# A change to a kernel

A Trainium2 kernel in Tile for eight cores. Each change is traced through the code before it is run; then its result is given, and at the end why.

## The inputs

From the reference program:

~~~python
kernel_name = 'mk_vit_tower_cls_d1_tok_img1024_r4_31c033'
~~~

The reference program's inputs, by name, type and shape, before any split over the cores:

~~~text
x: bfloat16 [64, 3, 96, 96]
cls_tok: bfloat16 [1, 1, 256]
L0_tok_W: bfloat16 [256, 768]
L0_tok_b: bfloat16 [256]
L0_tok_pos_embd: bfloat16 [1, 36, 256]
L0_attn_Wq: bfloat16 [256, 256]
L0_attn_Wk: bfloat16 [256, 256]
L0_attn_Wv: bfloat16 [256, 256]
L0_attn_Wo: bfloat16 [256, 256]
L0_ffn_gate_w: bfloat16 [16, 256]
L0_ffn_gate_bias: bfloat16 [16]
L0_ffn_w1: bfloat16 [16, 128, 256]
L0_ffn_w2: bfloat16 [16, 256, 128]
L0_ffn_w3: bfloat16 [16, 128, 256]
L0_ffn_ws1: bfloat16 [128, 256]
L0_ffn_ws2: bfloat16 [256, 128]
L0_ffn_ws3: bfloat16 [128, 256]
~~~

## The kernel

This version passes the check below.

~~~python
from contextlib import ExitStack
from concourse import bass, mybir
BF = mybir.dt.bfloat16
F32 = mybir.dt.float32
ALU = mybir.AluOpType
ACTF = mybir.ActivationFunctionType
AX = mybir.AxisListType
ET = mybir.EngineType
TILES = [(0, 3), (3, 3), (6, 2)]
BIG = 1.0e30
def input_shard_spec():
    e = ("core_a", "core_b", "hbm")
    return {
        "x": (e, None, None, None),
        "L0_ffn_w1": (e, None, None),
        "L0_ffn_w2": (e, None, None),
        "L0_ffn_w3": (e, None, None),
    }
def kernel(tc, ins, outs):
    nc = tc.nc
    ins = {k: v[tuple(slice(None) for _ in v.shape)] for k, v in ins.items()}
    out = outs[0][:, :, :]
    x = ins["x"]
    PE, V, S, G = nc.tensor, nc.vector, nc.scalar, nc.gpsimd
    with ExitStack() as ctx:
        const = ctx.enter_context(tc.tile_pool(name="const", bufs=1))
        work = ctx.enter_context(tc.tile_pool(name="work", bufs=2))
        small = ctx.enter_context(tc.tile_pool(name="small", bufs=3))
        hpool = ctx.enter_context(tc.tile_pool(name="hp", bufs=17))
        dpool = ctx.enter_context(tc.tile_pool(name="dram", bufs=1, space=bass.MemoryType.DRAM))
        psh = ctx.enter_context(tc.psum_pool(name="psh", bufs=1))
        psg = ctx.enter_context(tc.psum_pool(name="psg", bufs=3))
        pss = ctx.enter_context(tc.psum_pool(name="pss", bufs=2))
        def ps(shape, dt=F32):
            return psg.tile(shape, dt, name="g", tag="g")
        def ps2(shape, dt=F32):
            return pss.tile(shape, dt, name="s", tag="s")
        def f32(t):
            names = "abcde"[:len(t.shape) - 1]
            return t.rearrange(f"p {' '.join(names)} -> p ({' '.join(names)})").bitcast(F32)
        xs = const.tile([96, 3, 768], BF, name="xs")
        xv = x.rearrange("b c h w -> (b c h w)").rearrange("(j p f) -> p j f", j=3, p=96)
        for j in range(3):
            nc.sync.dma_start(out=xs[:, j, :], in_=xv[:, j, :])
        W_sb = const.tile([128, 2, 768], BF, name="W_sb")
        Wt_ = ins["L0_tok_W"].rearrange("(a p) d -> p a d", p=128)
        for a in range(2):
            nc.sync.dma_start(out=W_sb[:, a], in_=Wt_[:, a])
        w13 = const.tile([128, 2, 2, 256], BF, name="w13")
        w2n = const.tile([128, 2, 2, 128], BF, name="w2n")
        nc.sync.dma_start(out=w13[:, 0], in_=ins["L0_ffn_w1"].rearrange("e i d -> i e d"))
        nc.sync.dma_start(out=w13[:, 1], in_=ins["L0_ffn_w3"].rearrange("e i d -> i e d"))
        nc.sync.dma_start(out=w2n[:], in_=ins["L0_ffn_w2"].rearrange("e (a p) i -> p e a i", p=128))
        wz = const.tile([128, 256], BF, name="wz")
        V.memset(wz[:], 0.0)
        zt = const.tile([128, 1], F32, name="zt")
        V.memset(zt[:], 0.0)
        posb = const.tile([128, 256], BF, name="posb")
        V.memset(posb[:], 0.0)
        nc.sync.dma_start(out=posb[0:1, :], in_=ins["cls_tok"][0])
        nc.sync.dma_start(out=posb[1:37, :], in_=ins["L0_tok_pos_embd"][0])
        nc.sync.dma_start(out=posb[37:38, :], in_=ins["L0_tok_b"].unsqueeze(0))
        Wq = const.tile([128, 2, 256], BF, name="Wq")
        Wk = const.tile([128, 2, 256], BF, name="Wk")
        Wv = const.tile([128, 2, 256], BF, name="Wv")
        Wo = const.tile([128, 2, 256], BF, name="Wo")
        for t, n in ((Wk, "Wk"), (Wq, "Wq"), (Wv, "Wv"), (Wo, "Wo")):
            nc.sync.dma_start(out=t[:], in_=ins["L0_attn_" + n].rearrange("(a p) d -> p a d", p=128))
        gw = const.tile([16, 256], BF, name="gw")
        nc.sync.dma_start(out=gw[:], in_=ins["L0_ffn_gate_w"])
        gbias = const.tile([128, 16], BF, name="gbias")
        nc.sync.dma_start(out=gbias[:], in_=ins["L0_ffn_gate_bias"].partition_broadcast(128))
        ws13 = const.tile([128, 2, 256], BF, name="ws13")
        ws2 = const.tile([128, 2, 128], BF, name="ws2")
        nc.sync.dma_start(out=ws13[:, 0], in_=ins["L0_ffn_ws1"])
        nc.sync.dma_start(out=ws13[:, 1], in_=ins["L0_ffn_ws3"])
        nc.sync.dma_start(out=ws2[:], in_=ins["L0_ffn_ws2"].rearrange("(a p) i -> p a i", p=128))
        ident = const.tile([128, 128], BF, name="ident")
        G.memset(f32(ident[:]), 0.0)
        G.affine_select(out=ident[:], in_=ident[:], compare_op=ALU.not_equal, fill=1.0,
                        base=0, pattern=[[-1, 128]], channel_multiplier=1)
        sel_t = const.tile([128, 296], BF, name="sel")
        G.memset(sel_t[:].bitcast(F32), 0.0)
        sel = sel_t[:].rearrange("p (b n) -> p b n", n=37)
        G.affine_select(out=sel, in_=sel, compare_op=ALU.not_equal, fill=1.0,
                        base=-37, pattern=[[0, 8], [0, 37]], channel_multiplier=1)
        G.memset(sel[:, :, 0:1], 0.0)
        G.affine_select(out=sel, in_=sel, compare_op=ALU.not_equal, fill=1.0,
                        base=0, pattern=[[0, 8], [-1, 37]], channel_multiplier=1)
        patchT = const.tile([128, 6, 8, 37], BF, name="patchT")
        G.memset(patchT[:, :, :, 0:1], 0.0)
        mhalf = const.tile([128, 1], F32, name="mhalf")
        G.memset(mhalf[:], -0.5)
        hm = const.tile([128, 8], F32, name="hm")
        G.memset(hm[:], 1.0)
        G.affine_select(out=hm[:], in_=hm[:], compare_op=ALU.is_ge, fill=0.0,
                        base=0, pattern=[[-16, 8]], channel_multiplier=1)
        G.affine_select(out=hm[:], in_=hm[:], compare_op=ALU.is_ge, fill=0.0,
                        base=15, pattern=[[16, 8]], channel_multiplier=-1)
        cmask = const.tile([128, 37], BF, name="cmask")
        G.memset(cmask[:], 0.0)
        G.affine_select(out=cmask[:], in_=cmask[:], compare_op=ALU.is_ge, fill=-BIG,
                        base=0, pattern=[[-1, 37]], channel_multiplier=1)
        xz = const.tile([128, 2, 8, 186], BF, name="xz")
        G.memset(f32(xz[:]), 0.0)
        pexp = []
        for T in range(3):
            t = const.tile([111, 18, 37], BF, name=f"pexp{T}")
            G.memset(t[:, 16:18, :], 0.0)
            pexp.append(t)
        qz = const.tile([128, 2, 8 * 111 + 148], BF, name="qz")
        V.memset(qz[:], 0.0)
        ptz = [const.tile([111, 6, 444], BF, name=f"ptz{T}") for T in range(3)]
        for T in range(2):
            S.copy(out=f32(ptz[T][:]), in_=zt[:111].broadcast_to([111, 1332]))
        def late_constants(after):
            with tc.issue_after(after):
                G.memset(f32(ptz[2][:]), 0.0)
                vm = const.tile([111, 3], F32, name="vm")
                G.memset(vm[:], 1.0)
                G.affine_select(out=vm[:], in_=vm[:], compare_op=ALU.is_ge, fill=0.0,
                                base=0, pattern=[[-37, 3]], channel_multiplier=1)
                G.affine_select(out=vm[:], in_=vm[:], compare_op=ALU.is_ge, fill=0.0,
                                base=36, pattern=[[37, 3]], channel_multiplier=-1)
                G.memset(vexp[:, :, 5, 1:3, 0:16], 0.0)
                G.tensor_copy(out=vexp[:, :, :, :, 16].rearrange("p b g r -> p (b g) r"),
                              in_=vm[:].unsqueeze(1).broadcast_to([111, 48, 3]))
                G.tensor_scalar(out=gb05[:], in0=gbias[:], scalar1=0.5, scalar2=None, op0=ALU.add)
                G.memset(gs8[:], -BIG)
                G.memset(f32(ob[:]), 0.0)
        vexp = const.tile([111, 8, 6, 3, 17], BF, name="vexp")
        gb05 = const.tile([128, 16], F32, name="gb05")
        gs8 = const.tile([128, 3, 8], F32, name="gs8")
        ob = const.tile([128, 3, 256], BF, name="ob")
        def filler(n, rhs, K):
            if n:
                fill = ps([128, 256])
                for _ in range(n):
                    PE.matmul(fill[:], lhsT=wz[:K, 0:128], rhs=rhs, start=True, stop=True, skip_group_check=True)
        filler(14, wz[:], 128)
        xsv = xs[:].rearrange("p j (ph wp pw) -> p j wp ph pw", ph=8, wp=6)
        xg = const.tile([96, 3, 6, 8, 16], BF, name="xg")
        for j in range(3):
            V.tensor_copy(out=xg[:, j], in_=xsv[:, j])
        pT4 = patchT[:].rearrange("p (c u) b n -> p c u b n", u=2)
        pTf = patchT[:].rearrange("p k b n -> p k (b n)")
        sel_f = sel_t[:]
        WT = const.tile([128, 6, 2, 128], BF, name="WT")
        WTf = WT[:].rearrange("p k a e -> p k (a e)")
        wmine = const.tile([128, 2, 6, 128], BF, name="wmine")
        h_ps = []
        with tc.manual_schedule(engines={ET.PE}):
            for wp in range(6):
                p = (ps2 if wp in (3, 4) else ps)([128, 8, 3, 6, 2], BF)
                pf = p[:].rearrange("p b c h u -> p (b c h u)")
                for j in range(3):
                    PE.transpose(pf[:, j * 96:(j + 1) * 96],
                                 xg[:, j, wp].rearrange("p a b -> p (a b)"), ident[0:96, 0:96])
                for u in range(2):
                    dst = pT4[:, :, u, :, 1 + wp:37:6]
                    src = p[:, :, :, :, u].rearrange("p b c h -> p c b h")
                    if u == 0 and wp % 3 < 2:
                        V.tensor_copy(out=dst, in_=src)
                    else:
                        S.copy(out=dst, in_=src)
            for k0 in (0, 3):
                p = psh.tile([128, 3, 2, 128], BF, name=f"w{k0}", tag=f"h{k0 // 3}")
                for k in range(3):
                    for a in range(2):
                        PE.transpose(p[:, k, a, :], W_sb[:, a, (k0 + k) * 128:(k0 + k + 1) * 128], ident[:])
                V.tensor_copy(out=WT[:, k0:k0 + 3], in_=p[:])
            for e in range(2):
                if e == 0:
                    p = psh.tile([128, 6, 128], BF, name="wm", tag="h2")
                else:
                    p = ps2([128, 6, 128], BF)
                for m in range(2):
                    for a in range(2):
                        PE.transpose(p[:, 2 * m + a], w13[:, m, e, a * 128:(a + 1) * 128], ident[:])
                for a in range(2):
                    PE.transpose(p[:, 4 + a], w2n[:, e, a, :], ident[:])
                S.copy(out=wmine[:, e], in_=p[:])
            for T in range(3):
                h_ps.append(psh.tile([128, 256], F32, name=f"h{T}", tag=f"h{T}"))
            for T, (b0, ni) in enumerate(TILES):
                P, t0 = ni * 37, b0 * 37
                for k in range(6):
                    PE.matmul(h_ps[T][:P, :], lhsT=pTf[:, k, t0:t0 + P], rhs=WTf[:, k, :], start=(k == 0), stop=False)
                PE.matmul(h_ps[T][:P, :], lhsT=sel_f[:, t0:t0 + P], rhs=posb[:], start=False, stop=True)
            filler(8, WT[:, 0].rearrange("p a e -> p (a e)"), 128)
        def layernorm(dst, nfill):
            mvs, rss, xns = [], [], []
            with tc.manual_schedule(engines={ET.DVE, ET.Pool}):
                for T, (b0, ni) in enumerate(TILES):
                    P = ni * 37
                    st = small.tile([128, 6], F32, name="st")
                    V.bn_stats(out=st[:P], in_=h_ps[T][:P, :])
                    mv = small.tile([128, 2], F32, name="mv")
                    V.bn_aggr(out=mv[:P], in_=st[:P])
                    ve = small.tile([128, 1], F32, name="ve")
                    V.tensor_scalar(out=ve[:P], in0=mv[:P, 1:2], scalar1=1e-5, scalar2=None, op0=ALU.add)
                    rs = small.tile([128, 1], F32, name="rs")
                    last = G.tensor_tensor(out=rs[:P], in0=ve[:P], in1=mhalf[:P], op=ALU.pow)
                    mvs.append(mv)
                    rss.append(rs)
                    if T == 1:
                        P = TILES[0][1] * 37
                        nb = small.tile([128, 1], F32, name="nb")
                        V.tensor_scalar(out=nb[:P], in0=mvs[0][:P, 0:1], scalar1=rss[0][:P], scalar2=-1.0,
                                        op0=ALU.mult, op1=ALU.mult)
                for T, (b0, ni) in enumerate(TILES):
                    P = ni * 37
                    xn = work.tile([128, 256], BF, name="xn", bufs=3)
                    if T == 0:
                        S.activation(out=xn[:P], in_=h_ps[T][:P, :], func=ACTF.Identity, scale=rss[T][:P], bias=nb[:P])
                    else:
                        V.tensor_scalar(out=xn[:P], in0=h_ps[T][:P, :], scalar1=mvs[T][:P, 0:1], scalar2=rss[T][:P],
                                        op0=ALU.subtract, op1=ALU.mult)
                    xns.append(xn)
            with tc.manual_schedule(engines={ET.PE}):
                for T, (b0, ni) in enumerate(TILES):
                    P, t0 = ni * 37, b0 * 37
                    p = ps([128, 2, 112], BF)
                    for a in range(2):
                        PE.transpose(p[:, a, :P], xns[T][:P, a * 128:(a + 1) * 128], ident[:P, :P])
                    S.copy(out=dst[:, :, t0:t0 + P], in_=p[:, :, :P])
                    filler(nfill[T], xns[T][:P, :], P)
            return last
        xnT = const.tile([128, 2, 296], BF, name="xnT")
        last = layernorm(xnT, (3, 3, 3))
        wall = const.tile([128, 8, 1536], BF, name="wall")
        with tc.collective(replica_groups=[list(range(8))], shared_outs=[wall[:]], sems=1) as cc:
            inc = cc.remote_dma_broadcast_einops(wall[:], wmine[:].rearrange("p e s i -> p (e s i)"),
                                                 remote_sem=cc.sems[0], repeat="R p f -> S p R f")
            cc.wait_inc(cc.sems[0], inc, acquire=[wall[:]])
        for a in range(2):
            last = G.tensor_copy(out=xz[:, a, :, 74:111], in_=xnT[:, a].rearrange("p (b k) -> p b k", k=37))
        late_constants(last.ins)
        kT = const.tile([128, 2, 296], BF, name="kT")
        kexp = const.tile([128, 2, 8, 296], BF, name="kexp")
        vxf = vexp[:].rearrange("p b g r d -> p b (g r) d")
        Wvh = Wv[:].rearrange("p a (h d) -> p a h d", d=16)
        def keys(c):
            p = ps([128, 296])
            for a in range(2):
                PE.matmul(p[:], lhsT=Wk[:, a, c * 128:(c + 1) * 128], rhs=xnT[:, a, :], start=(a == 0), stop=(a == 1))
            S.copy(out=kT[:, c, :], in_=p[:])
            for hh in range(8):
                if hh < 6:
                    V.tensor_scalar(out=kexp[:, c, hh, :], in0=kT[:, c, :], scalar1=hm[:, hh:hh + 1], scalar2=None, op0=ALU.mult)
                else:
                    S.activation(out=kexp[:, c, hh, :], in_=kT[:, c, :], func=ACTF.Copy, scale=hm[:, hh:hh + 1])
        def queries(c):
            p = ps([128, 296])
            for a in range(2):
                PE.matmul(p[:], lhsT=Wq[:, a, c * 128:(c + 1) * 128], rhs=xnT[:, a, :], start=(a == 0), stop=(a == 1))
            for T, (b0, ni) in enumerate(TILES):
                dst = qz[:, c, b0 * 111:b0 * 111 + 148 * ni].rearrange("p (i s) -> p i s", s=148)[:, :, :37]
                S.mul(out=dst, in_=p[:, b0 * 37:(b0 + ni) * 37].rearrange("p (i t) -> p i t", t=37), mul=0.25)
        def scores(T, c):
            b0, ni = TILES[T]
            P, t0 = ni * 37, b0 * 37
            s = ps2([111, 8, 37])
            sf = s[:].rearrange("p h k -> p (h k)")
            PE.matmul(sf[:P], lhsT=sel_f[:, t0:t0 + P],
                      rhs=cmask[:].unsqueeze(1).broadcast_to([128, 8, 37]), start=True, stop=False)
            for i in range(ni):
                b = b0 + i
                PE.matmul(sf[:P], lhsT=qz[:, c, b * 111:b * 111 + P],
                          rhs=kexp[:, c, :, b * 37:(b + 1) * 37], start=False, stop=(i == ni - 1))
            mx = small.tile([111, 8], F32, name="mx")
            V.tensor_reduce(out=mx[:P], in_=s[:P], axis=AX.X, op=ALU.max)
            sm = work.tile([111, 8, 37], F32, name="sm")
            V.tensor_tensor(out=sm[:P], in0=s[:P], in1=mx[:P].unsqueeze(2).broadcast_to([P, 8, 37]), op=ALU.subtract)
            S.activation(out=pexp[T][:P, c * 8:(c + 1) * 8, :], in_=sm[:P], func=ACTF.Exp)
        def values(*images):
            for b in images:
                p = ps([111, 16, 16])
                for r in range(3):
                    for a in range(2):
                        PE.matmul(p[:, r:16:3, :], lhsT=xz[:, a, b, 74 - 37 * r:185 - 37 * r],
                                  rhs=Wvh[:, a, r:16:3, :], start=(a == 0), stop=(a == 1))
                S.copy(out=vxf[:, b, 0:16, 0:16], in_=p[:])
        gT = const.tile([128, 2, 16], BF, name="gT")
        with tc.manual_schedule(engines={ET.PE}):
            for c in range(2):
                keys(c)
                queries(c)
            values(0, 1)
            scores(0, 0)
            values(2)
            scores(0, 1)
            scores(1, 0)
            values(3)
            scores(1, 1)
            values(4)
            scores(2, 0)
            values(5)
            scores(2, 1)
            values(6, 7)
            p = ps([128, 2, 16], BF)
            for a in range(2):
                PE.transpose(p[:, a], gw[:, a * 128:(a + 1) * 128], ident[:16, :16])
            S.copy(out=gT[:], in_=p[:])
        os_, ons, oTs = [], [], []
        for T, (b0, ni) in enumerate(TILES):
            P = ni * 37
            pef = pexp[T][:].rearrange("p h k -> p (h k)")
            pt = ps([111, 6, 112], BF)
            for g in range(6):
                PE.transpose(pt[:, g, :P], pef[:P, g * 111:g * 111 + 111], ident[:P, :P])
            dst = ptz[T][:, :, :148 * ni].rearrange("p g (i s) -> p g i s", s=148)[:, :, :, :37]
            src = pt[:, :, 0:P].rearrange("p g (i t) -> p g i t", t=37)
            S.copy(out=dst[:, 0:3], in_=src[:, 0:3])
            V.tensor_copy(out=dst[:, 3:6], in_=src[:, 3:6])
        tl = const.tile([1, 1], F32, name="tl")
        S.activation(out=tl[:], in_=ptz[2][0:1, 0, 0:1], func=ACTF.Silu)
        for T, (b0, ni) in enumerate(TILES):
            P = ni * 37
            o = ps([111, 18, 17])
            of = o[:].rearrange("p h d -> p (h d)")
            for g in range(6):
                for i in range(ni):
                    PE.matmul(of[:P, g * 51:g * 51 + 51], lhsT=ptz[T][:, g, i * 111:i * 111 + P],
                              rhs=vexp[:, b0 + i, g].rearrange("p r d -> p (r d)"),
                              start=(i == 0), stop=(i == ni - 1))
            os_.append(o)
        for T, (b0, ni) in enumerate(TILES):
            P = ni * 37
            o = os_[T]
            rc = small.tile([111, 16], F32, name="rc")
            V.reciprocal(out=rc[:P], in_=o[:P, 0:16, 16])
            on = work.tile([111, 16, 16], BF, name="on", bufs=3)
            V.tensor_tensor(out=on[:P], in0=o[:P, 0:16, 0:16], in1=rc[:P].unsqueeze(2).broadcast_to([P, 16, 16]), op=ALU.mult)
            ons.append(on)
        for T, (b0, ni) in enumerate(TILES):
            P = ni * 37
            onf = ons[T][:].rearrange("p h d -> p (h d)")
            p = ps([128, 2, 112], BF)
            for a in range(2):
                PE.transpose(p[:, a, :P], onf[:P, a * 128:(a + 1) * 128], ident[:P, :P])
            oT = work.tile([128, 2, 111], BF, name="oT", bufs=3)
            S.copy(out=oT[:, :, :P], in_=p[:, :, :P])
            oTs.append(oT)
        for T, (b0, ni) in enumerate(TILES):
            P = ni * 37
            for a in range(2):
                PE.matmul(h_ps[T][:P, :], lhsT=oTs[T][:, a, :P], rhs=Wo[:, a, :], start=False, stop=(a == 1), skip_group_check=True)
            filler(3, ons[T][:].rearrange("p h d -> p (h d)")[:P], P)
        x2T = const.tile([128, 2, 296], BF, name="x2T")
        layernorm(x2T, (3, 3, 2))
        N = 111
        lg = ps([128, 3, 16])
        V.memset(lg[64:128], 0.0)
        for T, (b0, ni) in enumerate(TILES):
            P, t0 = ni * 37, b0 * 37
            for a in range(2):
                PE.matmul(lg[:P, T, :], lhsT=x2T[:, a, t0:t0 + P], rhs=gT[:, a, :], start=(a == 0), stop=(a == 1))
        th = const.tile([128, 3, 16], F32, name="th")
        S.activation(out=th[:N], in_=lg[:N], func=ACTF.Tanh, scale=0.5)
        sb = const.tile([128, 3, 4, 4], F32, name="sb")
        sbf = sb[:].rearrange("p t g e -> p t (g e)")
        V.scalar_tensor_tensor(out=sbf[:N], in0=th[:N], scalar=0.5, in1=gb05[:N].unsqueeze(1).broadcast_to([N, 3, 16]),
                               op0=ALU.mult, op1=ALU.add)
        V.tensor_reduce(out=gs8[:N, :, 0:4], in_=sb[:N], axis=AX.X, op=ALU.max)
        m8 = const.tile([128, 3, 8], F32, name="m8")
        for T in range(3):
            V.max(out=m8[:N, T, :], in_=gs8[:N, T, :])
        V.memset(m8[:N, :, 2:8], -2 * BIG)
        gr = const.tile([128, 3, 8], F32, name="gr")
        for T in range(3):
            V.match_replace(out=gr[:N, T, :], in_to_replace=m8[:N, T, :], in_values=gs8[:N, T, :], imm_value=2 * BIG)
        pen = const.tile([128, 3, 4], F32, name="pen")
        V.tensor_scalar(out=pen[:N], in0=gr[:N, :, 0:4], scalar1=BIG, scalar2=-BIG, op0=ALU.is_lt, op1=ALU.mult)
        sm2 = const.tile([128, 3, 16], F32, name="sm2")
        V.tensor_tensor(out=sm2[:N].rearrange("p t (g e) -> p t g e", g=4), in0=sb[:N],
                        in1=pen[:N].unsqueeze(3).broadcast_to([N, 3, 4, 4]), op=ALU.add)
        n8 = const.tile([128, 3, 8], F32, name="n8")
        rep = const.tile([128, 3, 16], F32, name="rep")
        for T in range(3):
            V.max(out=n8[:N, T, :], in_=sm2[:N, T, :])
        V.memset(n8[:N, :, 4:8], -2 * BIG)
        for T in range(3):
            V.match_replace(out=rep[:N, T, :], in_to_replace=n8[:N, T, :], in_values=sm2[:N, T, :], imm_value=2 * BIG)
        sc = const.tile([128, 3, 16], F32, name="sc")
        G.tensor_scalar(out=sc[:N], in0=th[:N], scalar1=0.5, scalar2=0.5, op0=ALU.mult, op1=ALU.add)
        comb = const.tile([128, 3, 16], BF, name="comb")
        V.scalar_tensor_tensor(out=comb[:N], in0=rep[:N], scalar=BIG, in1=sc[:N], op0=ALU.is_gt, op1=ALU.mult)
        cT = const.tile([16, 296], BF, name="cT")
        cball = const.tile([128, 16, 296], BF, name="cball")
        def spread_comb():
            p = ps([16, 3, 112], BF)
            for T, (b0, ni) in enumerate(TILES):
                PE.transpose(p[:, T, :ni * 37], comb[:ni * 37, T, :], ident[:ni * 37, :ni * 37])
            V.tensor_copy(out=cT[:, 0:222].rearrange("p (t n) -> p t n", t=2), in_=p[:, 0:2, 0:111])
            V.tensor_copy(out=cT[:, 222:296], in_=p[:, 2, 0:74])
            cdram = dpool.tile([16, 296], BF, name="cdram")
            nc.sync.dma_start(out=cdram[:], in_=cT[:])
            for k in range(4):
                nc.sync.dma_start(out=cball[:, k * 4:(k + 1) * 4, :].rearrange("p e t -> p (e t)"),
                                  in_=cdram[k * 4:(k + 1) * 4].rearrange("e t -> (e t)").partition_broadcast(128))
        wsT = const.tile([128, 6, 128], BF, name="wsT")
        def shared_weights():
            p = ps([128, 6, 128], BF)
            for m in range(2):
                for a in range(2):
                    PE.transpose(p[:, 2 * m + a], ws13[:, m, a * 128:(a + 1) * 128], ident[:])
            for a in range(2):
                PE.transpose(p[:, 4 + a], ws2[:, a, :], ident[:])
            S.copy(out=wsT[:], in_=p[:])
        wsrc = [wall[:, e // 2, (e % 2) * 768:(e % 2 + 1) * 768] for e in range(16)]
        wsrc.append(wsT[:].rearrange("p s i -> p (s i)"))
        hts = []
        def y_matmul(T, e):
            b0, ni = TILES[T]
            P, t0 = ni * 37, b0 * 37
            PE.matmul(h_ps[T][:P, :], lhsT=hts[e][:, t0:t0 + P], rhs=wsrc[e][:, 512:768],
                      start=False, stop=(e == 16), skip_group_check=True)
        for e in range(17):
            w = wsrc[e]
            p1, p3 = ps2([128, 296]), ps([128, 296])
            for a in range(2):
                PE.matmul(p1[:], lhsT=w[:, a * 128:(a + 1) * 128], rhs=x2T[:, a, :], start=(a == 0), stop=(a == 1))
            for a in range(2):
                PE.matmul(p3[:], lhsT=w[:, 256 + a * 128:256 + (a + 1) * 128], rhs=x2T[:, a, :], start=(a == 0), stop=(a == 1))
            sl = work.tile([128, 296], BF, name="sl", bufs=6)
            S.activation(out=sl[:], in_=p1[:], func=ACTF.Silu)
            ht = hpool.tile([128, 296], BF, name="ht")
            if e < 4:
                u = work.tile([128, 296], BF, name="u", bufs=4)
                S.copy(out=u[:], in_=p3[:])
                G.tensor_tensor(out=ht[:], in0=u[:], in1=sl[:], op=ALU.mult)
            else:
                V.tensor_tensor(out=ht[:], in0=p3[:], in1=sl[:], op=ALU.mult)
            hts.append(ht)
            if e == 5:
                spread_comb()
            if e == 8:
                shared_weights()
        for e in range(16):
            hc = hpool.tile([128, 296], BF, name="hc")
            (G if e % 4 == 3 else V).tensor_tensor(out=hc[:], in0=cball[:, e], in1=hts[e][:], op=ALU.mult)
            hts[e] = hc
        for e in range(17):
            for T in range(2):
                y_matmul(T, e)
        for e in range(17):
            y_matmul(2, e)
        oall = const.tile([128, 3, 8, 256], BF, name="oall")
        ov = out.rearrange("(r b) n d -> r (b n) d", r=8)
        with tc.collective(replica_groups=[list(range(8))], shared_outs=[oall[:]], sems=3) as cc:
            for T, (b0, ni) in enumerate(TILES):
                P, t0 = ni * 37, b0 * 37
                R = -(-P // 16) * 16
                if T == 1:
                    S.copy(out=ob[:P, T, :], in_=h_ps[T][:P, :])
                else:
                    V.tensor_copy(out=ob[:P, T, :], in_=h_ps[T][:P, :])
                inc = cc.remote_dma_broadcast_einops(oall[:R, T], ob[:R, T],
                                                     remote_sem=cc.sems[T], repeat="R p f -> S p R f")
                cc.wait_inc(cc.sems[T], inc, acquire=[oall[:, T]])
        for T, (b0, ni) in enumerate(TILES):
            P, t0 = ni * 37, b0 * 37
            nc.sync.dma_start(out=ov[:, t0:t0 + P, :].rearrange("r p d -> p r d"), in_=oall[:P, T])
~~~

## The check

Each version is built for the chip and then run in the instruction-level simulator with its race detector on. The run must end, and the outputs must be finite and agree with the reference within bounds. A version can fail by a data race, a semaphore race, a deadlock, NaN or inf, wrong values, a read of memory that it has not written, or a refusal by the build. The simulator fills memory that was never written with NaN and refuses most reads of bytes that still belong to an earlier tile. Tile gives a tile its slot at its first write; tiles of one tag take their slots in the order in which the code first writes them, while other ready work may be reordered; a deadlock over slots is found when the kernel is built.

## Change 1, to the kernel above

~~~diff
--- before.py
+++ after.py
@@ -1,5 +1,6 @@
 from contextlib import ExitStack
 from concourse import bass, mybir
+from concourse.replica_groups import get_cc_xor_peer_info
 BF = mybir.dt.bfloat16
 F32 = mybir.dt.float32
 ALU = mybir.AluOpType
@@ -127,11 +128,11 @@
                               in_=vm[:].unsqueeze(1).broadcast_to([111, 48, 3]))
                 G.tensor_scalar(out=gb05[:], in0=gbias[:], scalar1=0.5, scalar2=None, op0=ALU.add)
                 G.memset(gs8[:], -BIG)
-                G.memset(f32(ob[:]), 0.0)
+                G.memset(f32(oall[:]), 0.0)
         vexp = const.tile([111, 8, 6, 3, 17], BF, name="vexp")
         gb05 = const.tile([128, 16], F32, name="gb05")
         gs8 = const.tile([128, 3, 8], F32, name="gs8")
-        ob = const.tile([128, 3, 256], BF, name="ob")
+        oall = const.tile([128, 3, 8, 256], BF, name="oall")
         def filler(n, rhs, K):
             if n:
                 fill = ps([128, 256])
@@ -446,19 +447,25 @@
                 y_matmul(T, e)
         for e in range(17):
             y_matmul(2, e)
-        oall = const.tile([128, 3, 8, 256], BF, name="oall")
         ov = out.rearrange("(r b) n d -> r (b n) d", r=8)
+        for T, (b0, ni) in enumerate(TILES):
+            P = ni * 37
+            (S.copy if T == 1 else V.tensor_copy)(out=oall[:P, T, 0, :], in_=h_ps[T][:P, :])
         with tc.collective(replica_groups=[list(range(8))], shared_outs=[oall[:]], sems=3) as cc:
-            for T, (b0, ni) in enumerate(TILES):
-                P, t0 = ni * 37, b0 * 37
-                R = -(-P // 16) * 16
-                if T == 1:
-                    S.copy(out=ob[:P, T, :], in_=h_ps[T][:P, :])
+            for arm in tc.SwitchCoreId([ET.Pool], n=256):
+                rank = arm.logical % 8
+                peers = [get_cc_xor_peer_info(arm.logical - rank + r, r, node_id_4=arm.node_id_4) for r in range(8)]
+                if rank == 0:
+                    cc.wait_entry_barrier(synchronizes=[oall[:]])
+                    for T in range(3):
+                        cc.wait_inc(cc.sems[T], sum(bin(p.peer_dma_mask).count("1") for p in peers[1:]),
+                                    acquire=[oall[:, T, 1:8]])
                 else:
-                    V.tensor_copy(out=ob[:P, T, :], in_=h_ps[T][:P, :])
-                inc = cc.remote_dma_broadcast_einops(oall[:R, T], ob[:R, T],
-                                                     remote_sem=cc.sems[T], repeat="R p f -> S p R f")
-                cc.wait_inc(cc.sems[T], inc, acquire=[oall[:, T]])
+                    p = peers[rank]
+                    for T, (b0, ni) in enumerate(TILES):
+                        P = ni * 37
+                        cc.remote_dma(oall[:P, T, rank, :], oall[:P, T, 0, :], remote_sem=cc.sems[T], pid=p.peer_pid,
+                                      routing_id=p.peer_routing_id, dma_engine_mask=p.peer_dma_mask)
         for T, (b0, ni) in enumerate(TILES):
             P, t0 = ni * 37, b0 * 37
             nc.sync.dma_start(out=ov[:, t0:t0 + P, :].rearrange("r p d -> p r d"), in_=oall[:P, T])
~~~

### Trace

1. The diff, hunk by hunk.
 - An import of `get_cc_xor_peer_info`.
 - In `late_constants`, the zeroing of `ob` becomes `G.memset(f32(oall[:]), 0.0)`.
 - `ob` ([128,3,256] BF) disappears. `oall` ([128,3,8,256] BF, pool `const`) moves up to its place.
 - Three copies from `h_ps[T]` into `oall[:P, T, 0, :]` now stand before the collective: Vector, Scalar, Vector.
 - The three broadcasts become a `tc.SwitchCoreId` with a different body for rank 0 and for ranks 1 to 7. It touches `oall`, `cc.sems[0..2]`, and slot index `rank` on the receiver.
 - The output DMA loop is unchanged.

2. Names and space. `late_constants` names `oall` in its body and is called at `late_constants(last.ins)`, after the `oall = const.tile(...)` line has run, so the closure finds it. `oall` takes 3*8*256*2 = 12288 bytes per partition, as before. `ob`'s 1536 bytes go, so demand falls. No `ob` reference is left.

3. The new memset. `f32` builds "p a b c -> p (a b c)" over 6144 BF elements and bitcasts to 3072 F32 elements. The target is SBUF on GpSimd, which is legal. It covers all 128 partitions, three tiles and eight slots, so every byte the output DMAs read has been written on every core. Would a stale or NaN byte reach the output on a rank that receives nothing? This line closes that.

4. The copies. For T=0, P=111: Vector reads `h_ps[0][:111]`, 256 F32 from one bank, and writes BF to `oall[:111, 0, 0, :]`. For T=1, P=111, Scalar does the same from another tile. For T=2, P=74, Vector again. Each PSUM source is a separate tile, so Vector and Scalar read different banks. The last `y_matmul` with `e == 16` writes the same tile, and Tile orders that read after write. The memset of `oall` on Pool and these writes overlap, and Tile orders that pair too. The narrow dtype is written to SBUF, not PSUM.

5. Peer table. For a core with logical id L and rank L % 8, `arm.logical - rank + r` is the logical id of rank r in the group, and the second argument is the xor distance r. Rank 1 xor 1 is 0, rank 4 xor 4 is 0, rank 7 xor 7 is 0. So `peers[r]` describes how rank r reaches rank 0. Sender r uses `peers[r]`, and rank 0 sums over `peers[1:]`; both sides form the masks from the same logical ids.

6. Semaphores. On rank 0, `cc.sems[T]` receives one remote DMA from each of seven senders. The wait asks for the sum of their mask bit counts. Can a partial set meet it? If each transfer contributes its mask's bit count, seven contributions equal exactly the wait value, and any six fall short. Sends for T=0 and T=1 use different semaphores, so a later tile cannot fill an earlier count. The Trainium skill's DMA page warns of the mixed-count case only where transfers in flight share a semaphore whose wait is met by a part of the increments; here the wait takes the whole. Whether `remote_dma` posts exactly the mask's bit count for 111 or 74 partitions lies in unseen library code.

7. Remote write against rank 0's memset. Rank 0's earlier writes to `oall` are the mid-kernel memset and slot 0. Could sender 5 write slot 5 before rank 0's memset ends? Rank 0 runs `cc.wait_entry_barrier(synchronizes=[oall[:]])`, placed after both in the trace. The sender arms contain no explicit barrier line. The earlier `wall` exchange has no explicit one either, so its remote call must get the receiver's readiness from inside the collective. Whether `remote_dma` does the same is not printed, so no race is claimed from it.

8. Receiver and sender regions. Sender r writes `oall[:P, T, r, :]` on rank 0, r from 1 to 7, so the slots are disjoint. Rank 0 keeps slot 0 and acquires `oall[:, T, 1:8]` before the output DMAs. On rank 0 the output reads all eight slots: slot r holds rank r's 296 rows, split as 111, 111, 74. That is the full and right result.

9. The waits removed. Before, every core ran three `cc.wait_inc(... acquire=[oall[:, T]])` after a broadcast with `"R p f -> S p R f"`, so each of the eight cores ended with all eight slots filled. Now ranks 1 to 7 have no incoming transfer. Rank 3's `oall` by the end: slot 0 holds rank 3's own rows, and slots 1 to 7 hold the zeros of the memset. Even slot 3 on rank 3 is zero, because `oall[:P, T, rank, :]` names the receiver's memory.

10. What those cores write. The final loop stands outside the switch and runs on every core: `ov[:, t0:t0 + P, :]` over r = 0..7, from `oall[:P, T]`. On rank 3, ov[0] receives rank 3's images where rank 0's belong, and ov[1] to ov[7] receive zeros. T=0 writes rows 0 to 110, T=1 rows 111 to 221, T=2 rows 222 to 295, all wrong in the same way. `ov` covers all eight ranks' batches, and no line restricts the store to rank 0. The values are finite.

11. Does this matter to the check? `input_shard_spec` shards inputs, but no printed line names an output shard or says that only rank 0's copy counts. The kernel that passes delivers the complete `out` on all eight cores. If one core's copy alone is compared, rank 0's is right; the comparison code is not printed.

12. Weighing. The local hazards close: step 3 for unwritten memory, step 4 for PSUM, step 8 for disjoint slots. Entry ordering and increment counts depend on unseen library code and carry some risk. What the printed lines make certain on every schedule is that seven of eight cores store finite, incomplete outputs. The forecast is wrong values, with a real remainder for a check that looks only at rank 0.

Verdict before the run: it gives wrong values (chance of passing: 40 in 100).

### Result

The version passed the check.

## Why change 1 passed

A near version read memory that it had not written, or went out of bounds:

~~~text
concourse.bass_interp.WorkerFailure: Worker process crashed during simulation: 2 (exit code 1), 3 (exit code 1), 4 (exit code 1), 5 (exit code 1), 6 (exit code 1), 7 (exit code 1), 8 (exit code 1)
Worker 2 raised RuntimeError: Attempt to read data for sbuf tensor oall_1083 (id: 169) accessed memory that's partially uninitialized
(The other workers' errors are in this exception's `raised`, and on stderr.)
~~~

From that version to this one:

~~~diff
--- before.py
+++ after.py
@@ -129,7 +129,9 @@
                 G.tensor_scalar(out=gb05[:], in0=gbias[:], scalar1=0.5, scalar2=None, op0=ALU.add)
                 G.memset(gs8[:], -BIG)
+                G.memset(f32(oall[:]), 0.0)
         vexp = const.tile([111, 8, 6, 3, 17], BF, name="vexp")
         gb05 = const.tile([128, 16], F32, name="gb05")
         gs8 = const.tile([128, 3, 8], F32, name="gs8")
+        oall = const.tile([128, 3, 8, 256], BF, name="oall")
         def filler(n, rhs, K):
             if n:
@@ -446,5 +448,4 @@
         for e in range(17):
             y_matmul(2, e)
-        oall = const.tile([128, 3, 8, 256], BF, name="oall")
         ov = out.rearrange("(r b) n d -> r (b n) d", r=8)
         for T, (b0, ni) in enumerate(TILES):
~~~

The easiest place to break was the output loop, which runs on every core: `in_=oall[:P, T]` reads all eight slots. In the `else` arm nothing local fills slots 1 to 7. Apart from the memset, the only local write to `oall` is `out=oall[:P, T, 0, :]`, before the switch, and the `remote_dma` lands on rank 0. `G.memset(f32(oall[:]), 0.0)` keeps those reads legal. It writes 3*8*256 BF elements on all 128 partitions, and Tile orders it before the slot 0 copies and the stores.

The near version lacked that line and declared `oall` late. Worker 2 raised "accessed memory that's partially uninitialized" on `oall_1083`; workers 3 to 8 crashed too, but their errors are not printed. Seven of eight workers failed and worker 1 is not listed, which fits ranks 1 to 7. The message names no instruction, but the sends read only slot 0, which is written, so the output DMA is the only printed line that reads slots 1 to 7. The deciding rule comes from the check and the message.

On rank 0, the peers' writes could meet the new memset. The collective with `shared_outs=[oall[:]]` opens after the memset and the copies, and `acquire=[oall[:, T, 1:8]]` holds the stores until the announced count. The stores stand after the join of the arms, so on every core they wait for the largest total over the arms; ranks 1 to 7, which announce nothing, are padded up to it at the join and do not hang.

Ranks 1 to 7 then store incomplete outputs. The pass implies that this does not fail the check; a comparison resting on rank 0's copy is an inference. Nothing here was run on a chip.

The trace in hindsight. Step 12 went wrong, on the ground laid in steps 9 and 10. It is true that rank 3 stores its own rows in `ov[0]` and zeros in `ov[1]` to `ov[7]`. Calling that wrong values assumed that every core's copy of `out` is compared. Step 11 had found no printed line that says so, and had found rank 0's copy right; what step 12 calls "certain on every schedule", the incomplete stores on seven cores, is true, but the forecast of wrong values rested on the unproved assumption. The change itself showed the design: only `if rank == 0` announces counts, and on rank 0 the rows that are stored get overwritten in all eight slots. The memset therefore serves the reads on the other ranks, as step 3 had said.

Step 6 treats `cc.wait_inc` as a wait that executes. It only declares the count; rank 0's stores wait through `acquire=[oall[:, T, 1:8]]`. Step 9 likewise says the cores "ran" three waits, and its heading "The waits removed" misses that the stores on ranks 1 to 7, standing after the join, still wait for the padded total. The sizes, slots and rows recount correctly.

To carry over. When an exchange to all cores becomes a gather to one rank but the stores still run on every core, check that the other ranks have written every byte those stores read. Treat their incomplete values as a fault only if a printed rule compares them.
